# A change to a kernel

A Trainium2 kernel in Tile. Each change is traced through the code before it is run; then its result is given, and at the end why.

## The reference

~~~python
import numpy as np
import jax
import jax.numpy as jnp
def _softmax(x, axis=-1):
    return jax.nn.softmax(x, axis=axis)
def _gelu(x):
    return jax.nn.gelu(x, approximate=True)
def _silu(x):
    return jax.nn.silu(x)
def _sigmoid(x):
    return jax.nn.sigmoid(x)
def _layernorm(x, axis=-1, eps=1e-05):
    m = jnp.mean(x, axis=axis, keepdims=True)
    v = jnp.var(x, axis=axis, keepdims=True)
    return (x - m) / jnp.sqrt(v + eps)
def _scatter_add(tgt, idx, src, axis=0):
    return tgt.at[idx].add(src)
def _segment_sum(src, seg, n):
    return jax.ops.segment_sum(src, seg, n)
kernel_name = 'mk_prb_d1_jaxref_r4_628b53'
def setup_inputs(seed: int=0):
    np.random.seed(seed)
    _w = jnp.asarray
    def _L0_attn_setup():
        import jax, jax.numpy as jnp
        import numpy as np
        import math
        E = 512
        H = 16
        D = E // H
        def _alibi_slopes(n):
            def pow2_slopes(n):
                start = 2 ** (-2 ** (-(math.log2(n) - 3)))
                return [start * start ** i for i in range(n)]
            if math.log2(n).is_integer():
                return pow2_slopes(n)
            c = 2 ** math.floor(math.log2(n))
            return pow2_slopes(c) + _alibi_slopes(2 * c)[::2][:n - c]
        def _alibi_bias(seq_len):
            slopes = jnp.asarray(_alibi_slopes(H), dtype=jnp.float32)
            pos = jnp.arange(seq_len)
            rel = jnp.abs(pos[None, :] - pos[:, None]).astype(jnp.float32)
            return -slopes[:, None, None] * rel[None, :, :]
        key = jax.random.key(seed)
        ks = jax.random.split(key, 5)
        B, S = (2, 512)
        scale = 1.0 / math.sqrt(E)
        x = jax.random.normal(ks[0], (B, S, E), dtype=jnp.float32)
        Wq = jax.random.normal(ks[1], (E, E), dtype=jnp.float32) * scale
        Wk = jax.random.normal(ks[2], (E, E), dtype=jnp.float32) * scale
        Wv = jax.random.normal(ks[3], (E, E), dtype=jnp.float32) * scale
        Wo = jax.random.normal(ks[4], (E, E), dtype=jnp.float32) * scale
        z = jnp.zeros((E,), dtype=jnp.float32)
        return {'x': x, 'Wq': Wq, 'bq': z, 'Wk': Wk, 'bk': z, 'Wv': Wv, 'bv': z, 'Wo': Wo, 'bo': z}
    _L0_attn_in = _L0_attn_setup()
    def _L0_ffn_setup():
        import jax, jax.numpy as jnp
        import numpy as np
        TOP_K = 2
        key = jax.random.key(seed)
        k1, k2, k3, k4 = jax.random.split(key, 4)
        B, S, H, I, E = (2, 256, 512, 352, 8)
        hidden_states = jax.random.normal(k1, (B, S, H), dtype=jnp.float32)
        gate_w = jax.random.normal(k2, (E, H), dtype=jnp.float32) * (1.0 / np.sqrt(H))
        w1 = jax.random.normal(k3, (E, 2 * I, H), dtype=jnp.float32) * (1.0 / np.sqrt(H))
        w2 = jax.random.normal(k4, (E, H, I), dtype=jnp.float32) * (1.0 / np.sqrt(I))
        return {'hidden_states': hidden_states, 'gate_w': gate_w, 'w1': w1, 'w2': w2}
    _L0_ffn_in = _L0_ffn_setup()
    _d = {'L0_attn_x': _L0_attn_in['x'], 'L0_attn_Wq': _L0_attn_in['Wq'], 'L0_attn_bq': _L0_attn_in['bq'], 'L0_attn_Wk': _L0_attn_in['Wk'], 'L0_attn_bk': _L0_attn_in['bk'], 'L0_attn_Wv': _L0_attn_in['Wv'], 'L0_attn_bv': _L0_attn_in['bv'], 'L0_attn_Wo': _L0_attn_in['Wo'], 'L0_attn_bo': _L0_attn_in['bo'], 'L0_ffn_gate_w': _L0_ffn_in['gate_w'], 'L0_ffn_w1': _L0_ffn_in['w1'], 'L0_ffn_w2': _L0_ffn_in['w2']}
    _x0 = _d['L0_attn_x']
    _d['L0_attn_x'] = jax.random.normal(jax.random.fold_in(jax.random.key(seed), 1), (4, 1024, 512), dtype=_x0.dtype)
    del _x0
    return _d
def reference(L0_attn_x, L0_attn_Wq, L0_attn_bq, L0_attn_Wk, L0_attn_bk, L0_attn_Wv, L0_attn_bv, L0_attn_Wo, L0_attn_bo, L0_ffn_gate_w, L0_ffn_w1, L0_ffn_w2):
    def _L0_attn_ref(x, Wq, bq, Wk, bk, Wv, bv, Wo, bo):
        import jax, jax.numpy as jnp
        import numpy as np
        import math
        E = 512
        H = 16
        D = E // H
        def _alibi_slopes(n):
            def pow2_slopes(n):
                start = 2 ** (-2 ** (-(math.log2(n) - 3)))
                return [start * start ** i for i in range(n)]
            if math.log2(n).is_integer():
                return pow2_slopes(n)
            c = 2 ** math.floor(math.log2(n))
            return pow2_slopes(c) + _alibi_slopes(2 * c)[::2][:n - c]
        def _alibi_bias(seq_len):
            slopes = jnp.asarray(_alibi_slopes(H), dtype=jnp.float32)
            pos = jnp.arange(seq_len)
            rel = jnp.abs(pos[None, :] - pos[:, None]).astype(jnp.float32)
            return -slopes[:, None, None] * rel[None, :, :]
        B, S, _ = x.shape
        def proj(W, b):
            return (x @ W.T + b).reshape(B, S, H, D).transpose(0, 2, 1, 3)
        q = proj(Wq, bq)
        k = proj(Wk, bk)
        v = proj(Wv, bv)
        scores = jnp.einsum('bhqd,bhkd->bhqk', q, k) / math.sqrt(D)
        causal = jnp.triu(jnp.ones((S, S), dtype=bool), k=1)
        scores = jnp.where(causal[None, None], -jnp.inf, scores)
        scores = scores + _alibi_bias(S)[None]
        probs = jax.nn.softmax(scores, axis=-1)
        out = jnp.einsum('bhqk,bhkd->bhqd', probs, v)
        out = out.transpose(0, 2, 1, 3).reshape(B, S, E)
        return out @ Wo.T + bo
    def _L0_ffn_ref(hidden_states, gate_w, w1, w2):
        import jax, jax.numpy as jnp
        import numpy as np
        TOP_K = 2
        B, S, H = hidden_states.shape
        E = gate_w.shape[0]
        T = B * S
        x = hidden_states.reshape(T, H)
        logits = jnp.einsum('th,eh->te', x, gate_w)
        probs = jax.nn.softmax(logits, axis=-1)
        topw, sel = jax.lax.top_k(probs, TOP_K)
        topw = topw / jnp.sum(topw, axis=-1, keepdims=True)
        combine = jnp.zeros((T, E), dtype=x.dtype).at[jnp.arange(T)[:, None], sel].add(topw)
        gate_up = jnp.einsum('th,eoh->eto', x, w1)
        g, u = jnp.split(gate_up, 2, axis=-1)
        act = jax.nn.silu(g) * u
        expert_out = jnp.einsum('eti,ehi->eth', act, w2)
        out = jnp.einsum('eth,te->th', expert_out, combine)
        return out.reshape(B, S, H)
    x = L0_attn_x
    xn = _layernorm(x, axis=-1)
    x = x + _L0_attn_ref(xn, L0_attn_Wq, L0_attn_bq, L0_attn_Wk, L0_attn_bk, L0_attn_Wv, L0_attn_bv, L0_attn_Wo, L0_attn_bo) + _L0_ffn_ref(xn, L0_ffn_gate_w, L0_ffn_w1, L0_ffn_w2)
    return x
_drawn_inputs = setup_inputs
def setup_inputs(seed=0):
    import zlib
    import numpy as np
    out = dict(_drawn_inputs(seed))
    spreads = {'L0_attn_bq': (0.0, 0.389),
     'L0_attn_bk': (0.0, 0.8),
     'L0_attn_bv': (0.0, 0.1),
     'L0_attn_bo': (0.0, 0.1)}
    factors = {}
    for name, (base, spread) in spreads.items():
        noise = np.random.default_rng([zlib.crc32(name.encode()), seed]).standard_normal(out[name].shape)
        drawn = base * np.exp(spread * noise) if base else spread * noise
        out[name] = jnp.asarray(drawn.astype(out[name].dtype))
    for name, factor in factors.items():
        out[name] = (out[name] * factor).astype(out[name].dtype)
    return out
~~~

## The kernel

This version passes the check below. Parts that the changes do not touch are left out, as marked.

~~~python
import math
from contextlib import ExitStack
import concourse.bass as bass
import concourse.tile as tile
from concourse import mybir
from concourse.masks import make_identity
from concourse._compat import with_exitstack
F32 = mybir.dt.float32
BF16 = mybir.dt.bfloat16
U32 = mybir.dt.uint32
AF = mybir.ActivationFunctionType
ALU = mybir.AluOpType
PSUM = bass.MemoryType.PSUM
P = 128
EPS = 1e-5
MASKED = 1e30
HUGE = 3e38
def alibi_slopes(n):
    start = 2 ** (-(2 ** (-(math.log2(n) - 3))))
    return [start * start**i for i in range(n)]
@with_exitstack
def kernel_body(
# ... lines 23 to 38 left out
):
    nc = tc.nc
    T, E = x.shape
    S = T // B
    H = 16
    D = E // H
    HC = P // D
    NC = E // P
    NT = T // P
    ST = S // P
    QB = 512
    NQ = S // QB
    QT = QB // P
    NE = gateT.shape[1]
    FI = w2T.shape[1]
    slopes = alibi_slopes(H)
    const = ctx.enter_context(tc.tile_pool(name="const", bufs=1))
    dram = ctx.enter_context(tc.tile_pool(name="dram", bufs=1, space=bass.MemoryType.DRAM))
    LG = 4
    xn_d = [dram.tile([P, NC, LG * P], F32, name=f"xn_d{g}") for g in range(NT // LG)]
    xr_d = dram.tile([T, E], F32, name="xr_d")
    o_d = [dram.tile([P, NC, QB], F32, name=f"o_d{g}") for g in range(NT // QT)]
    ident = const.tile([P, P], F32, tag="ident", name="ident")
    identb = const.tile([P, P], BF16, tag="identb", name="identb")
    TOP = 2
    BLK = P
    HALF = BLK // 2
    PURE = T * TOP // BLK - (NE - 1)
    NBLK = PURE + (2 * (NE - 1) + NE) // 2
    ys_d = dram.tile([NBLK * BLK, E], F32, name="ys_d")
    slot = const.tile([P, TOP, NT], U32, tag="slot", name="slot")
    share = const.tile([P, NT, TOP], F32, tag="share", name="share")
    token = const.tile([P, NBLK], U32, tag="token", name="token")
    eid = const.tile([P, PURE + 2 * (NBLK - PURE)], U32, tag="eid", name="eid")
    ident = const.tile([P, P], F32, tag="ident", name="ident")
    identb = const.tile([P, P], BF16, tag="identb", name="identb")
    eps = const.tile([P, 1], F32, tag="eps", name="eps")
# ... lines 76 to 78 left out
    bq_sb = const.tile([P, NC], F32, tag="bq", name="bq_sb")
    bk_sb = const.tile([P, NC], F32, tag="bk", name="bk_sb")
    bv_sb = const.tile([P, NC], F32, tag="bv", name="bv_sb")
    bo_sb = const.tile([P, E], F32, tag="bo", name="bo_sb")
    def load_consts():
        nc.sync.dma_start(bq_sb, bq.rearrange("(c p) -> p c", p=P))
        nc.sync.dma_start(bk_sb, bk.rearrange("(c p) -> p c", p=P))
        nc.sync.dma_start(bv_sb, bv.rearrange("(c p) -> p c", p=P))
        nc.sync.dma_start(bo_sb, bo.partition_broadcast(P))
    qscale = const.tile([P, NC], F32, tag="qscale", name="qscale")
    def set_qscale():
        for h in range(H):
            p0 = (h % HC) * D
            nc.gpsimd.memset(
                qscale[p0 : p0 + D, h // HC : h // HC + 1], -1.0 / (math.sqrt(D) * slopes[h])
            )
    with ExitStack() as actx:
        wp = actx.enter_context(tc.tile_pool(name="wp", bufs=1))
        qkv = actx.enter_context(tc.tile_pool(name="qkv", bufs=1))
        sp = actx.enter_context(tc.tile_pool(name="sp", bufs=2))
        hctx = ExitStack()
        banks = {
            "ring": hctx.enter_context(tc.tile_pool(name="ps_h", bufs=7, space=PSUM)),
            "routing": hctx.enter_context(tc.tile_pool(name="ps_r", bufs=1, space=PSUM)),
        }
        def bank(shape, dtype, name):
            return banks["ring"].tile(shape, dtype, tag="s", name=name)
        INV = 3 + P // D
        NK = ST
        def set_attention():
            rel = wp.tile([P, S], F32, tag="rel", name="rel")
# ... lines 110 to 125 left out
            place = wp.tile([P, NK], F32, tag="place", name="place")
# ... lines 127 to 133 left out
            slope_sb = wp.tile([P, H], F32, tag="slope", name="slope_sb")
            kbias = wp.tile([P, H, NK], F32, tag="kbias", name="kbias")
# ... lines 136 to 138 left out
            qplace = wp.tile([P, QT, HC], F32, tag="qplace", name="qplace")
# ... lines 140 to 146 left out
            quarter = wp.tile([P, P], BF16, tag="quarter", name="quarter")
            nc.gpsimd.memset(quarter, 1.0)
            ones_b = wp.tile([P, P], BF16, tag="ones_b", name="ones_b")
# ... lines 150 to 163 left out
            pick_inv = wp.tile([P, P], BF16, tag="pick_inv", name="pick_inv")
# ... lines 165 to 169 left out
            for k in range(2):
                t3 = wp.tile([P, QT, HC, D], BF16, tag=f"terms{k}", name=f"terms{k}")
# ... lines 172 to 176 left out
        wv_sb = wp.tile([P, NC, E], F32, tag="wv", name="wv_sb")
        wo_sb = wp.tile([P, NC, E], F32, tag="wo", name="wo_sb")
        def load_wv():
            nc.sync.dma_start(wv_sb, wvT.rearrange("(i p) o -> p i o", p=P))
        def load_wo():
            nc.sync.dma_start(wo_sb, woT.rearrange("(i p) o -> p i o", p=P))
        every_row = wp.tile([P, NC, P], F32, tag="bv_rows", name="bv_rows")
        def project_bias():
            ps = bank([P, E], F32, name="pbv")
            for c in range(NC):
                nc.tensor.matmul(
                    ps,
                    lhsT=every_row[:, c, :],
                    rhs=wo_sb[:, c, :],
                    start=(c == 0),
                    stop=(c == NC - 1),
                )
            return ps
        units = [(b, c) for b in range(B) for c in range(NC)]
        xnT, qs, ks, vs, oTs, mTs = {}, {}, {}, {}, {}, {}
        lctx = ExitStack()
        ln = lctx.enter_context(tc.tile_pool(name="ln", bufs=2))
        def once(name, shape, dtype=F32):
            return ln.tile(shape, dtype, tag=name, name=name, bufs=1)
        def after_norm(name, shape, dtype=F32):
            return ln.tile(shape, dtype, tag="xg", name=name, bufs=XG)
        gate_sb = once("gate", [P, NC, D])
        nc.gpsimd.memset(gate_sb, 0.0)
        def load_gate():
            nc.sync.dma_start(gate_sb[:, :, :NE], gateT.rearrange("(c p) n -> p c n", p=P))
        top = const.tile([P, NT, 8], F32, tag="top8", name="top8")
# ... lines 208 to 213 left out
        NP = NT // 2
        XG, XZ = 5, 6
        def pair_rows(d, p):
            return d[2 * p * P : 2 * (p + 1) * P, :].rearrange("(n p) e -> p n e", p=P)
        def load_pair(p, split=()):
            if XG <= p < XG + XZ:
                t = sp.tile([P, S], F32, tag="z", name=f"xz{p}", bufs=XZ)
                t = t.rearrange("p (n e) -> p n e", n=2)
            else:
                t = ln.tile([P, 2, E], F32, tag="xg", name=f"xg{p}", bufs=XG)
# ... lines 224 to 230 left out
        def xt(t):
            return pairs[t // 2][:, t % 2, :]
        def norm_stats(g):
            mv = ln.tile([P, LG, 2], F32, tag="mv", name=f"mv{g}")
            for n in range(LG):
                stats = ln.tile([P, 6], F32, tag="stats", name=f"stats{g}_{n}")
                nc.vector.bn_stats(stats, xt(g * LG + n))
                nc.vector.bn_aggr(mv[:, n, :], stats)
            rstd = ln.tile([P, LG, 1], F32, tag="rstd", name=f"rstd{g}")
            mvs[g], rstds[g] = mv, rstd
        def norm_root(g):
            nc.scalar.activation(rstds[g], mvs[g][:, :, 1:2], AF.Sqrt, bias=eps)
        def norm_rows(g):
            mv, rstd = mvs.pop(g), rstds.pop(g)
            nc.vector.reciprocal(rstd, rstd)
            shift = ln.tile([P, 1], F32, tag="shift", name=f"shift{g}")
# ... lines 247 to 258 left out
        def norm_first():
            mv = ln.tile([P, LG, 2], F32, tag="mv", name="mv0")
            rstd = ln.tile([P, LG, 1], F32, tag="rstd", name="rstd0")
            def stats_(n):
                stats = ln.tile([P, 6], F32, tag="stats", name=f"stats0_{n}")
                nc.vector.bn_stats(stats, xt(n))
                nc.vector.bn_aggr(mv[:, n, :], stats)
                nc.scalar.activation(rstd[:, n, :], mv[:, n, 1:2], AF.Sqrt, bias=eps)
            def rows(n):
                r, m = rstd[:, n, :], mv[:, n, 0:1]
                nc.vector.reciprocal(r, r)
                if n % 2 == 0:
                    nc.vector.tensor_scalar(xt(n), xt(n), m, r, ALU.subtract, ALU.mult)
                    return
                shift = ln.tile([P, 1], F32, tag="shift", name=f"shift0_{n}")
                nc.vector.scalar_tensor_tensor(shift, m, -1.0, r, ALU.mult, ALU.mult)
                nc.scalar.activation(xt(n), xt(n), AF.Identity, bias=shift, scale=r)
# ... lines 276 to 280 left out
        def norm_turn(g):
            b, s = g // NQ, g % NQ
            if b == 0:
                xT = qkv.tile([P, NC, QB], F32, tag="xnT", name=f"xnT_{b}_{s}", bufs=2)
                xnT[b, s] = xT
            else:
                xT = ln.tile([P, NC, QB], F32, tag="xT", name=f"xT{g}", bufs=2)
# ... lines 288 to 299 left out
        def norm_gate(g):
# ... lines 301 to 313 left out
            lgT = ln.tile([P, LG * P], F32, tag="lgT", name=f"lgT{g}", bufs=1)
            nc.scalar.copy(lgT, plg)
            lgTs[g] = lgT
        def norm_top(g):
# ... lines 318 to 327 left out
            logits = ln.tile([P, LG, NE], F32, tag="logits", name=f"logits{g}")
# ... lines 329 to 333 left out
        NB = T // BLK
        def set_route():
            def ramp(name, n, step=1, channel=0):
                t = once(name, [P, n])
                nc.gpsimd.iota(
                    t,
                    pattern=[[step, n]],
                    base=0,
                    channel_multiplier=channel,
                    allow_small_or_imprecise_dtypes=True,
                )
                return t
# ... lines 346 to 369 left out
        psum = banks["routing"].tile([P, QB], F32, tag="o", name="routing")
        COLS = NBLK
# ... lines 372 to 377 left out
        def norm_pick(g):
            ts = slice(g * LG, (g + 1) * LG)
            idf = ln.tile([P, LG, TOP], F32, tag="idf", name=f"idf{g}")
# ... lines 381 to 393 left out
        def norm_rank(g):
            ts = slice(g * LG, (g + 1) * LG)
            for w, of in ((before, picked), (every, ahead_)):
                nc.tensor.matmul(
                    p_rank[:, ts, :].rearrange("p t e -> p (t e)"),
                    lhsT=w,
                    rhs=of[:, ts, :].rearrange("p t e -> p (t e)"),
                    start=(w is before),
                    stop=(w is every),
                    skip_group_check=True,
                )
        def count_pairs():
            nc.tensor.matmul(
                p_count, lhsT=every, rhs=ahead_[:, NT, :], start=True, stop=True, skip_group_check=True
            )
        def route():
            def prefix(src, n, name):
                d, k = 1, 0
                while d < n:
                    dst = once(f"{name}{k % 2}", list(src.shape))
                    nc.vector.tensor_copy(dst[..., :d], src[..., :d])
                    nc.vector.tensor_tensor(dst[..., d:], src[..., d:], src[..., : n - d], ALU.add)
                    src, d, k = dst, 2 * d, k + 1
                return src
            def small(name, n=NE):
                return once(name, [P, n])
# ... lines 420 to 455 left out
            def every_tile(v):
                return v.unsqueeze(1).to_broadcast([P, NT, NE])
# ... lines 458 to 476 left out
            NH = 2 * (NBLK - PURE)
# ... lines 478 to 495 left out
            CH = 8
            made = []
            def fill_table():
                t0, place_, both = made.pop(0)
                for k in range(TOP * CH):
                    nc.tensor.matmul(
                        ptab,
                        lhsT=place_[:, k // CH, k % CH, :],
                        rhs=both[:, k // CH, k % CH].rearrange("p v c -> p (v c)"),
                        start=(t0 == 0 and k == 0),
                        stop=(t0 + CH == NT and k == TOP * CH - 1),
                        skip_group_check=True,
                    )
            for t0 in range(0, NT, CH):
# ... lines 510 to 517 left out
                both = ln.tile([P, TOP, CH, 2, COLS], BF16, tag="xT", name=f"both{t0}", bufs=2)
# ... lines 519 to 548 left out
            ex = const.tile([P, NT, 1], F32, tag="ex", name="ex")
# ... lines 550 to 554 left out
        def load_x(b):
            for s in range(NQ):
                t = qkv.tile([P, NC, QB], F32, tag="xnT", name=f"xnT_{b}_{s}", bufs=2)
                nc.sync.dma_start(t, xn_d[b * NQ + s])
                xnT[b, s] = t
        wqks = {}
        def load_wqk(name, b, c):
            if (name, b, c) in wqks:
                return
            t = wp.tile([P, NC, P], F32, tag="wqk", name=f"w{name}_{b}_{c}", bufs=3)
            w = (wqT if name == "q" else wkT)[:, c * P : (c + 1) * P]
            nc.sync.dma_start(t, w.rearrange("(i p) o -> p i o", p=P))
            wqks[name, b, c] = t
        def qk_pieces(b, c):
# ... lines 569 to 573 left out
            def piece(which, s):
                ps = bank([P, QB], F32, name=f"p{which}_{b}_{c}_{s}")
                for i in range(NC):
                    nc.tensor.matmul(
                        ps,
                        lhsT=ws[which][:, i, :],
                        rhs=xnT[b, s][:, i, :],
                        start=(i == 0),
                        stop=(i == NC - 1),
                    )
                dst = qkv.tile([P, QB], F32, tag=which, name=f"{which}_{b}_{c}_{s}", bufs=5)
                if which == "q" and c < 2 and b == 0:
                    nc.scalar.activation(
                        dst,
                        ps,
                        AF.Identity,
                        bias=bqs[:, c : c + 1],
                        scale=qscale[:, c : c + 1],
                    )
                    qs[b, c, s] = dst
                elif which == "q":
                    nc.vector.tensor_scalar(
                        dst, ps, bq_sb[:, c : c + 1], qscale[:, c : c + 1], ALU.add, ALU.mult
                    )
                    qs[b, c, s] = dst
                else:
                    nc.scalar.activation(dst, ps, AF.Identity, bias=bk_sb[:, c : c + 1])
                    ks[b, c, s] = dst
            return [lambda w=w, s=s: piece(w, s) for s in range(NQ) for w in "qk"]
        def v_pieces(b):
            def piece(t):
                ps = bank([P, E], F32, name=f"pv_{b}_{t}")
                for i in range(NC):
                    nc.tensor.matmul(
                        ps,
                        lhsT=xnT[b, t // QT][:, i, (t % QT) * P : (t % QT + 1) * P],
                        rhs=wv_sb[:, i, :],
                        start=(i == 0),
                        stop=(i == NC - 1),
                    )
                v = qkv.tile([P, E], F32, tag="v", name=f"v_{b}_{t}", bufs=12)
                if b == 0:
                    nc.scalar.copy(v, ps)
                else:
                    nc.vector.tensor_copy(v, ps)
                vs[b, t] = v
            return [lambda t=t: piece(t) for t in range(ST)]
        FCH = [(f, min(P, FI - f)) for f in range(0, FI, P)]
        NF = len(FCH)
        w1r = w1T.rearrange("n (c p) f -> n p c f", p=P)
        NH_F = FI // P
        EH = E // 2
        def expert_pieces():
# ... lines 627 to 633 left out
            def mixed(k):
                return k >= PURE
            def w1_tile(name):
                return phase["ex"].tile([P, 2, FI], F32, tag="w1", name=f"w1_{name}", bufs=6)
            def w2_tile(name):
                return phase["ex"].tile([P, E], F32, tag="w2", name=f"w2_{name}", bufs=4)
# ... lines 640 to 658 left out
            def load_two(k, gu, c):
                for i, e in enumerate(es[k]):
                    w = w1_tile(f"{k}_{gu}_{c}_{i}")
                    nc.sync.dma_start(
                        w,
                        w1r[bass.ds(e, 1), :, c : c + 2, gu * FI : (gu + 1) * FI].rearrange(
                            "o p c f -> p (o c) f"
                        ),
                    )
                    for d in range(2):
                        w1s[k, gu, c + d, i] = w[:, d, :]
# ... lines 670 to 700 left out
            def load_rows(k):
                if k is None:
                    return
                r = phase["ex"].tile([P, E], F32, tag="xs", name=f"xs_{k}", bufs=3)
                nc.gpsimd.indirect_dma_start(
                    out=r[:, :],
                    out_offset=None,
                    in_=xr_d[:, :],
                    in_offset=bass.IndirectOffsetOnAxis(ap=token[:, k : k + 1], axis=0),
                )
                rows[k] = r
            def turn(k):
                if k is None:
                    return
                xsT[k] = phase["ex"].tile([P, NC, P], F32, tag="xsT", name=f"xsT_{k}", bufs=2)
                ps = bank([P, NC, P], F32, name=f"pxs_{k}")
                r = rows.pop(k)
                for c in range(NC):
                    nc.tensor.transpose(ps[:, c, :], r[:, c * P : (c + 1) * P], ident)
                nc.vector.tensor_copy(xsT[k], ps)
            def strips(ps, tokens, ws, **flags):
                for q in range(P // D):
                    cols = slice(q * D, (q + 1) * D)
                    nc.tensor.matmul(
                        ps[cols, :],
                        lhsT=tokens[:, cols],
                        rhs=ws[q * D // HALF],
                        skip_group_check=True,
                        **flags,
                    )
            def half_up(k, gu):
                ps = bank([P, FI], F32, name=f"p{('gate', 'up')[gu]}_{k}")
                for c in range(NC):
                    if mixed(k):
                        strips(
                            ps,
                            xsT[k][:, c, :],
                            [w1s.pop((k, gu, c, i)) for i in range(2)],
                            start=(c == 0),
                            stop=(c == NC - 1),
# ... lines 741 to 750 left out
            def gate(k):
                turn_act(lead.get(k))
                ps = half_up(k, 0)
                if mixed(k):
                    load_two(k, 1, 2)
                th = phase["ex"].tile([P, FI], F32, tag="th", name=f"th_{k}", bufs=2)
                nc.scalar.activation(th, ps, AF.Tanh, scale=0.5)
                nc.vector.scalar_tensor_tensor(th, th, 1.0, ps, ALU.add, ALU.mult)
                acts[k] = th
            def up(k):
                ps = half_up(k, 1)
                th = acts[k]
                acts[k] = phase["ex"].tile([P, FI], F32, tag="act", name=f"act_{k}", bufs=2)
                nc.vector.scalar_tensor_tensor(acts[k], th, 0.5, ps, ALU.mult, ALU.mult)
                load_w1(follow.get(k))
                turn(follow.get(k))
            def turn_act(k):
                if k is None:
                    return
                ps = bank([P, NF, P], F32, name=f"pact_{k}")
                a = acts.pop(k)
                for f, (f0, m) in enumerate(FCH):
                    nc.tensor.transpose(ps[:m, f, :], a[:, f0 : f0 + m], ident)
                actT[k] = phase["ex"].tile([P, NF, P], F32, tag="actT", name=f"actT_{k}", bufs=2)
# ... lines 775 to 779 left out
            def down(k, part=None):
                cols = slice(0, E) if part is None else slice(part * EH, (part + 1) * EH)
                n = cols.stop - cols.start
                y = bank([P, n], F32, name=f"ye_{k}_{part}")
                a = actT[k]
                for f, (_, m) in enumerate(FCH):
                    flags = dict(start=(f == 0), stop=(f == NF - 1))
                    if part is None:
                        nc.tensor.matmul(y, lhsT=a[:m, f, :], rhs=w2s.pop((k, f))[:m, :], **flags)
                    else:
                        ws = [w2s.pop((k, part, f, i))[:m, :] for i in range(2)]
                        strips(y, a[:m, f, :], ws, **flags)
                if not part:
                    ys[k] = phase["ex"].tile([P, E], F32, tag="ye", name=f"yr_{k}", bufs=2)
                r = ys[k]
                nc.vector.tensor_tensor(r[:, cols], y, bo_sb[:, cols], ALU.add)
                if part == 0:
                    load_w2(k, 1)
                    return
                nc.sync.dma_start(ys_d[k * BLK : (k + 1) * BLK, :], r)
                load_w2(follow.get(k))
            def begin():
                load_w1(blocks[0])
                load_w2(blocks[0])
                for k in blocks[:3]:
                    load_rows(k)
            pieces = [(0.0, begin), (0.6, lambda: turn(blocks[0]))]
            for k in blocks:
                pieces.append((2.9, lambda k=k: gate(k)))
                ups = [(2.9, lambda k=k: up(k))]
                rows_ = (0.0, lambda k=k: load_rows(ahead_of.get(k)))
                j = lead.get(k)
                if j is None:
                    downs = []
                elif mixed(j):
                    downs = [(1.5, lambda j=j, part=part: down(j, part)) for part in range(2)]
                else:
                    downs = [(2.8, lambda j=j: down(j))]
                if mixed(k) or j is not None and mixed(j):
                    pieces += downs[:1] + ups + downs[1:]
                else:
                    pieces += ups + downs
                pieces.append(rows_)
            k = blocks[-1]
            assert not mixed(k)
            pieces += [(0.5, lambda: turn_act(k)), (2.8, lambda: down(k))]
            return pieces
        def s_width(g):
            s, j = S_GROUPS[g]
            return QB - max(j * P - s * QB, 0)
        def final_pieces(b):
            held = {}
            def load(i):
                t = b * ST + i
                xr = phase["fin"].tile([P, E], F32, tag="xr" if b < B - 1 else "held", name=f"xr{t}", bufs=4 if b < B - 1 else ST)
                nc.sync.dma_start(xr, x[t * P : (t + 1) * P, :])
                o = None
                if b < B - 1:
                    o = phase["fin"].tile([P, NC, P], F32, tag="ot", name=f"ot{t}", bufs=4)
                    cols = slice((i % QT) * P, (i % QT + 1) * P)
                    nc.sync.dma_start(o, o_d[b * NQ + i // QT][:, :, cols])
                gs = []
                for j in range(TOP):
                    g = phase["fin"].tile([P, E], F32, tag="g", name=f"g{t}_{j}", bufs=8)
                    nc.gpsimd.indirect_dma_start(
                        out=g[:, :],
                        out_offset=None,
                        in_=ys_d[:, :],
                        in_offset=bass.IndirectOffsetOnAxis(ap=slot[:, j, t : t + 1], axis=0),
                    )
                    gs.append(g)
                held[i] = xr, o, gs
            def project(t, xr, lhsTs):
                y = bank([P, E], F32, name=f"y{t}")
                for c in range(NC):
                    nc.tensor.matmul(
                        y, lhsT=lhsTs[c], rhs=wo_sb[:, c, :], start=(c == 0), stop=(c == NC - 1)
                    )
                nc.vector.tensor_tensor(xr, y, xr, ALU.add)
                nc.sync.dma_start(out[t * P : (t + 1) * P, :], xr)
            def piece(i):
                t = b * ST + i
                xr, o, gs = held[i]
                for j in range(TOP):
                    nc.vector.scalar_tensor_tensor(
                        xr, gs[j], share[:, t, j : j + 1], xr, ALU.mult, ALU.add
                    )
                if o is not None:
                    project(t, xr, [o[:, c, :] for c in range(NC)])
            def rest(i):
                cols = slice((i % QT) * P, (i % QT + 1) * P)
                project(
                    b * ST + i, held[i][0], [oTs[b, c, i // QT][:, cols] for c in range(NC)]
                )
            return load, piece, rest
        M_GROUPS = []
        for tiles in [(QT - 1,)] + [(i, ST - 2 - i) for i in range(QT, ST - 1)] + [(ST - 1,)]:
            L = (tiles[0] + 1) * P
            chunks = [[(tiles[0], k0, min(QB, L - k0), 0)] for k0 in range(0, L, QB)]
            for i in tiles[1:]:
                chunks[-1].append((i, 0, (i + 1) * P, QB - (i + 1) * P))
            M_GROUPS += chunks
        assert all(sum(n for _, _, n, _ in parts) == QB for parts in M_GROUPS)
        S_GROUPS = [(s, j) for s in range(NQ) for j in range((s + 1) * QT)]
        by_width = sorted(range(len(S_GROUPS)), key=lambda g: (s_width(g), -g))
        m_steps = sorted(by_width[len(S_GROUPS) - len(M_GROUPS) :])
        leasts, left = {}, {}
        zs = {}
        def largest(b, c, g):
            if g not in m_steps:
                return
            parts = M_GROUPS[m_steps.index(g)]
            pss = [bank([P, QB], F32, name=f"m_{b}_{c}_{g}_{h}") for h in range(HC)]
            for i, k0, n, col in sorted(parts, key=lambda p: -p[2]):
                s = i // QT
                for h in range(HC):
# ... lines 896 to 903 left out
            if parts[0][1] == 0:
                for h in range(HC):
                    zs[h] = sp.tile([P, S], F32, tag="z", name=f"z_{b}_{c}_{g}_{h}", bufs=6)
            ends = []
            for i, k0, n, col in parts:
                s = i // QT
                if s not in leasts:
                    leasts[s] = (
                        sp.tile([P, NQ, QT, HC], F32, tag="least", name=f"l_{b}_{c}_{s}"),
                        sp.tile([P, QT, HC], F32, tag="total", name=f"total_{b}_{c}_{s}"),
# ... lines 914 to 916 left out
                L = (i + 1) * P
                z0 = k0 if s > 0 or L == QB else S - L
                for h in range(HC):
                    nc.vector.tensor_tensor_reduce(
# ... lines 921 to 923 left out
                        scale=1.0,
                        scalar=HUGE if k0 == 0 else lt[:, k0 // QB - 1, i % QT, h : h + 1],
                        op0=ALU.add,
                        op1=ALU.min,
                        accum_out=lt[:, k0 // QB, i % QT, h : h + 1],
                    )
                if k0 + n == L:
                    top = sp.tile([P, HC], F32, tag="top", name=f"top_{b}_{c}_{i}", bufs=4)
# ... lines 932 to 936 left out
                    )
                    ends.append((i, L, z0 + n - L, top, leasts[s][1]))
            z = dict(zs)
            def sums(h, i, L, z0, top, total):
                nc.scalar.activation(
                    z[h][:, z0 : z0 + L],
                    z[h][:, z0 : z0 + L],
                    AF.Exp,
                    bias=top[:, h : h + 1],
                    scale=-slopes[c * HC + h],
                    accum_out=total[:, i % QT, h : h + 1],
                )
            for h in range(HC):
                for e in ends:
                    late_sums.append(lambda h=h, e=e: sums(h, *e))
            for i, *_ in ends:
                s = i // QT
                left[s] -= 1
                if left[s] == 0:
                    later.append([3, lambda s=s: finish_largest(b, c, s)])
                    later.append([5, lambda s=s: turn_largest(b, c, s)])
        later, late_sums = [], []
        def run_sums(share=1):
            for _ in range(len(late_sums) // share):
                late_sums.pop(0)()
        def run_later():
            for e in list(later):
                e[0] -= 1
                if e[0] == 0:
                    later.remove(e)
                    e[1]()
        def finish_largest(b, c, s):
            lt, total = leasts.pop(s)
            f = sp.tile([P, QT, HC, 2], F32, tag="f", name=f"f_{b}_{c}_{s}")
            nc.vector.tensor_tensor(f[:, :, :, 0], qplace, lt[:, s], ALU.subtract)
            nc.vector.reciprocal(f[:, :, :, 1], total)
            for k in range(3):
                term = terms[s % 2][:, :, :, k : k + INV + 1 : INV]
                nc.vector.tensor_copy(term, f)
                if k < 2:
                    nc.vector.tensor_tensor(f, f, term, ALU.subtract)
        def turn_largest(b, c, s):
            t3 = terms[s % 2]
            pt = bank([P, QT, P], BF16, name=f"pt_{b}_{c}_{s}")
            for i in range(QT):
                nc.tensor.transpose(
                    pt[:, i, :], t3[:, i].rearrange("p h d -> p (h d)"), identb
                )
            mT = sp.tile([P, QT, P], BF16, tag="mT", name=f"mT_{b}_{c}_{s}", bufs=3)
            nc.vector.tensor_copy(mT, pt)
            mTs[b, c, s] = mT.rearrange("p i q -> p (i q)")
        probs = {}
        def scores(b, c, g):
# ... lines 990 to 1023 left out
            for h in range(HC):
                hh = c * HC + h
                pr = sp.tile([P, QB], F32, tag="pr", name=f"pr_{b}_{c}_{g}_{h}", bufs=8)
# ... lines 1027 to 1034 left out
                if diagonal:
# ... lines 1036 to 1043 left out
                    )
                prs.append(pr)
            probs[b, c, g] = prs
        invs = {}
        def spread_inverse(b, c, s):
            ps = bank([P, QB], F32, name=f"pi_{b}_{c}_{s}")
            nc.tensor.matmul(ps, lhsT=pick_inv, rhs=mTs[b, c, s], start=True, stop=True)
            inv = sp.tile([P, QB], F32, tag="inv", name=f"inv_{b}_{c}_{s}", bufs=1)
            nc.vector.tensor_copy(inv, ps)
            invs[b, c, s] = inv
        def last_group(g):
            s, j = S_GROUPS[g]
            return j == (s + 1) * QT - 1
        def values(b, c, gs):
            s, j0 = S_GROUPS[gs[0]]
            q0 = max(j0 * P - s * QB, 0)
            o = bank([P, QB], F32, name=f"o_{b}_{c}_{gs[0]}")
            for k, g in enumerate(gs):
                j = S_GROUPS[g][1]
                q1 = max(j * P - s * QB, 0)
                prs = probs.pop((b, c, g))
                for h in range(HC):
                    col = c * P + h * D
                    nc.tensor.matmul(
# ... lines 1068 to 1070 left out
                        start=(k == 0),
                        stop=(k == len(gs) - 1),
                        skip_group_check=True,
                    )
            if j0 == 0:
                oTs[b, c, s] = sp.tile(
                    [P, QB], F32, tag="oT", name=f"oT_{b}_{c}_{s}", bufs=NC * NQ
                )
                nc.vector.tensor_copy(oTs[b, c, s], o)
                return
            oT = oTs[b, c, s]
            nc.vector.tensor_tensor(oT[:, q0:], oT[:, q0:], o[:, q0:], ALU.add)
            def divide():
                nc.vector.tensor_tensor(oT, oT, invs.pop((b, c, s)), ALU.mult)
                if b < B - 1:
                    nc.sync.dma_start(o_d[b * NQ + s][:, c, :], oT)
            if last_group(gs[-1]):
                later.append([1, divide])
        NG = len(S_GROUPS)
        assert NG >= len(M_GROUPS)
        actx.enter_context(tc.manual_schedule(engines=None))
        def route_pieces():
            stages = route()
            return [lambda: next(stages, None) for _ in range(1 + NT // 8 + 1)]
        def final_all():
            ops = [final_pieces(b) for b in range(B)]
            order = [(ops[b], i) for b in range(B - 1) for i in range(ST)]
            for i in range(ST):
                order.insert(i * B + B - 1, (ops[B - 1], i))
            ahead = 3
            def prime():
                for ops_, i in order[:ahead]:
                    ops_[0](i)
            res = [prime]
            for k, (ops_, i) in enumerate(order):
                def one(k=k, ops_=ops_, i=i):
                    if k + ahead < len(order):
                        nxt, ni = order[k + ahead]
                        nxt[0](ni)
                    ops_[1](i)
                res.append(one)
            return res, ops[B - 1][2]
        phase = {}
        def begin_experts():
            lctx.close()
            phase["ctx"] = ExitStack()
            phase["ex"] = phase["ctx"].enter_context(tc.tile_pool(name="ex", bufs=2))
        def begin_final():
            phase["ctx"].close()
            phase["fin"] = actx.enter_context(tc.tile_pool(name="fin", bufs=2))
        finals, rest = final_all()
        COL = 1.0 / QB
        PROJ, JOIN = 3.6, 1.5
        fills = [(0.0, begin_experts)] + expert_pieces() + [(0.0, begin_final), (3.0, finals[0])]
        fills += [(JOIN if k % B == B - 1 else PROJ, f) for k, f in enumerate(finals[1:])]
        fills += [(PROJ, lambda i=i: rest(i)) for i in range(QT)]
        def unit_todo(n):
            b, c = units[n]
            late = QT if c == 0 and b > 0 else 0
            early = QT if c == NC - 1 and b + 1 < B else 0
            return late + early + (2 * NQ if n + 2 < len(units) else 0)
        AV = 2
        def fixed(n, g):
            w = 0.0
            if n >= 0:
                w = 1.3 * s_width(g)
                if g % AV == 0:
                    w += sum(s_width((g - k - 1) % NG) for k in range(AV))
            return COL * (w + (QB if g in m_steps and n + 1 < len(units) else 0))
        every_fixed = [fixed(n, g) for n in range(-1, len(units)) for g in range(NG)]
        rate = (
            sum(w for w, _ in fills)
            + PROJ * sum(unit_todo(n) for n in range(len(units)))
            + sum(every_fixed)
        ) / len(every_fixed)
        spent, gap = 0.0, 0
        def fill(g, todo, count, small):
# ... lines 1148 to 1151 left out
            def done(w):
                nonlocal spent, empty
                spent += w
                if empty and w > 0:
                    if g in m_steps:
                        small()
                    empty = False
            if g not in m_steps:
                small()
            while todo and (count - len(todo) + 0.5) * NG <= count * (g + 1):
                todo.pop(0)()
                done(PROJ)
            while fills and spent + (0.0 if empty else fills[0][0] / 2) <= target:
                w, f = fills.pop(0)
                f()
                done(w)
            if empty and g in m_steps:
                small()
        load_pair(0, (nc.sync, nc.scalar))
# ... lines 1171 to 1173 left out
        bqs = const.tile([P, NC], F32, tag="bqs", name="bqs")
        iota_row, iota_col, steps, before, every = set_route()
# ... lines 1176 to 1186 left out
        GR = NT // LG
        nc.vector.memset(ahead_[:, 0, :], 0.0)
        for i in range(GR + 4):
# ... lines 1190 to 1196 left out
            if i >= 3:
                proj.pop(0)()
            if 0 <= i - 2 < GR:
                norm_gate(i - 2)
# ... lines 1201 to 1209 left out
            if i == 2:
                proj.pop(0)()
            if 1 <= i <= GR:
                norm_turn(i - 1)
# ... lines 1214 to 1219 left out
        for i, piece in enumerate(route_pieces()):
# ... lines 1221 to 1228 left out
        banks["ring"] = actx.enter_context(tc.tile_pool(name="ps", bufs=8, space=PSUM))
        for _ in range(2):
            fills.pop(0)[1]()
        for piece in proj:
# ... lines 1233 to 1259 left out
                def small():
                    run_sums(2)
                    if last_group(g):
                        spread_inverse(b, c, S_GROUPS[g][0])
                    run_later()
# ... lines 1265 to 1272 left out
def kernel(**inputs):
# ... lines 1274 to 1279 left out
    B, S, E = x.shape
    def turned(name):
        a = _np.asarray(inputs[name])
        return _np.ascontiguousarray(_np.swapaxes(a, -1, -2))
# ... lines 1284 to 1299 left out
    for name, a in laid.items():
        arrays[f"in_{name}"] = a
        args.append(
            nc.dram_tensor(f"in_{name}", a.shape, _mybir.dt.from_np(a.dtype), kind="ExternalInput").ap()
        )
    args.append(nc.dram_tensor("out_0", (B * S, E), F32, kind="ExternalOutput").ap())
# ... lines 1306 to 1310 left out
~~~

## The check

Each version is built for the chip and then run in the instruction-level simulator with its race detector on. The run must end, and the outputs must be finite and agree with the reference within bounds. A version can fail by a data race, a semaphore race, a deadlock, NaN or inf, wrong values, a read of memory that it has not written, or a refusal by the build. The simulator fills memory that was never written with NaN and refuses most reads of bytes that still belong to an earlier tile. Tile gives a tile its slot at its first write; tiles of one tag take their slots in the order in which the code first writes them, while other ready work may be reordered; a deadlock over slots is found when the kernel is built.

## Change 1, to the kernel above

~~~diff
--- before.py
+++ after.py
@@ -829,16 +829,25 @@
             return QB - max(j * P - s * QB, 0)
         def final_pieces(b):
             held = {}
-            def load(i):
+            def load(i, xr=None, o=None):
                 t = b * ST + i
-                xr = phase["fin"].tile([P, E], F32, tag="xr" if b < B - 1 else "held", name=f"xr{t}", bufs=4 if b < B - 1 else ST)
+                if xr is None:
+                    xr = phase["fin"].tile(
+                        [P, E],
+                        F32,
+                        tag="xr" if b < B - 1 else "held",
+                        name=f"xr{t}",
+                        bufs=4 if b < B - 1 else ST,
+                    )
                 nc.sync.dma_start(xr, x[t * P : (t + 1) * P, :])
-                o = None
                 if b < B - 1:
-                    o = phase["fin"].tile([P, NC, P], F32, tag="ot", name=f"ot{t}", bufs=4)
+                    if o is None:
+                        o = phase["fin"].tile([P, NC, P], F32, tag="ot", name=f"ot{t}", bufs=4)
                     cols = slice((i % QT) * P, (i % QT + 1) * P)
                     nc.sync.dma_start(o, o_d[b * NQ + i // QT][:, :, cols])
-                gs = []
+                held[i] = xr, o
+            def gather(i):
+                t = b * ST + i
                 for j in range(TOP):
                     g = phase["fin"].tile([P, E], F32, tag="g", name=f"g{t}_{j}", bufs=8)
                     nc.gpsimd.indirect_dma_start(
@@ -847,8 +856,7 @@
                         in_=ys_d[:, :],
                         in_offset=bass.IndirectOffsetOnAxis(ap=slot[:, j, t : t + 1], axis=0),
                     )
-                    gs.append(g)
-                held[i] = xr, o, gs
+                    held[i] += (g,)
             def project(t, xr, lhsTs):
                 y = bank([P, E], F32, name=f"y{t}")
                 for c in range(NC):
@@ -856,22 +864,27 @@
                         y, lhsT=lhsTs[c], rhs=wo_sb[:, c, :], start=(c == 0), stop=(c == NC - 1)
                     )
                 nc.vector.tensor_tensor(xr, y, xr, ALU.add)
+            def store(t, xr):
                 nc.sync.dma_start(out[t * P : (t + 1) * P, :], xr)
             def piece(i):
+                xr, o = held[i][:2]
+                if o is not None:
+                    project(b * ST + i, xr, [o[:, c, :] for c in range(NC)])
+            def join(i):
                 t = b * ST + i
-                xr, o, gs = held[i]
+                xr, o, *gs = held[i]
                 for j in range(TOP):
                     nc.vector.scalar_tensor_tensor(
                         xr, gs[j], share[:, t, j : j + 1], xr, ALU.mult, ALU.add
                     )
                 if o is not None:
-                    project(t, xr, [o[:, c, :] for c in range(NC)])
+                    store(t, xr)
             def rest(i):
+                t = b * ST + i
                 cols = slice((i % QT) * P, (i % QT + 1) * P)
-                project(
-                    b * ST + i, held[i][0], [oTs[b, c, i // QT][:, cols] for c in range(NC)]
-                )
-            return load, piece, rest
+                project(t, held[i][0], [oTs[b, c, i // QT][:, cols] for c in range(NC)])
+                store(t, held[i][0])
+            return load, gather, piece, join, rest, held
         M_GROUPS = []
         for tiles in [(QT - 1,)] + [(i, ST - 2 - i) for i in range(QT, ST - 1)] + [(ST - 1,)]:
             L = (tiles[0] + 1) * P
@@ -1099,17 +1112,42 @@
                 order.insert(i * B + B - 1, (ops[B - 1], i))
             ahead = 3
             def prime():
-                for ops_, i in order[:ahead]:
-                    ops_[0](i)
-            res = [prime]
-            for k, (ops_, i) in enumerate(order):
-                def one(k=k, ops_=ops_, i=i):
-                    if k + ahead < len(order):
-                        nxt, ni = order[k + ahead]
+                o = qkv.tile([P, NC, QB], F32, tag="xnT", name="ot_first", bufs=2)
+                xr = wp.tile([P, NC, E], F32, tag="wv", name="xr_first")
+                for n, (op, i) in enumerate(order[:ahead]):
+                    op[0](i, xr[:, n, :], o[:, :, n * P : (n + 1) * P])
+            waiting, unjoined = list(range(len(order))), list(range(len(order)))
+            def gathered(upto):
+                while waiting and waiting[0] <= upto:
+                    op, i = order[waiting[0]]
+                    if i not in op[5]:
+                        return
+                    waiting.pop(0)
+                    op[1](i)
+            def begin():
+                gathered(1)
+            def late(k):
+                back = (len(order) - 1 - k) // 2
+                return min(back, 3)
+            res = [prime, lambda: order[0][0][2](order[0][1]), begin]
+            for k, (op, i) in enumerate(order):
+                def join(upto):
+                    while unjoined and unjoined[0] <= upto:
+                        m = unjoined.pop(0)
+                        order[m][0][3](order[m][1])
+                def one(k=k, op=op, i=i):
+                    join(k - max(late(k), 1))
+                    if ahead <= k + ahead - 1 < len(order):
+                        nxt, ni = order[k + ahead - 1]
                         nxt[0](ni)
-                    ops_[1](i)
+                    gathered(min(k + 2, unjoined[0] + 3))
+                    if k > 0:
+                        op[2](i)
+                    join(k - late(k))
+                    if k + 1 == len(order):
+                        assert not waiting and not unjoined
                 res.append(one)
-            return res, ops[B - 1][2]
+            return res, ops[B - 1][4]
         phase = {}
         def begin_experts():
             lctx.close()
@@ -1120,9 +1158,12 @@
             phase["fin"] = actx.enter_context(tc.tile_pool(name="fin", bufs=2))
         finals, rest = final_all()
         COL = 1.0 / QB
-        PROJ, JOIN = 3.6, 1.5
-        fills = [(0.0, begin_experts)] + expert_pieces() + [(0.0, begin_final), (3.0, finals[0])]
-        fills += [(JOIN if k % B == B - 1 else PROJ, f) for k, f in enumerate(finals[1:])]
+        PROJ, JOIN = 3.6, 0.6
+        fills = [(0.0, begin_experts)] + expert_pieces()
+        fills.insert(len(fills) - 4, (0.0, finals[0]))
+        fills.insert(len(fills) - 1, (PROJ, finals[1]))
+        fills += [(0.0, begin_final), (0.0, finals[2]), (0.0, finals[3])]
+        fills += [(JOIN if k % B == B - 2 else PROJ, f) for k, f in enumerate(finals[4:])]
         fills += [(PROJ, lambda i=i: rest(i)) for i in range(QT)]
         def unit_todo(n):
             b, c = units[n]
~~~

### Trace

1. Hunks in the diff's order.
 - `load` takes an optional `xr` and `o`, and stores `held[i] = xr, o`.
 - The gathers move into `gather(i)`, which appends to `held[i]`. Tag "g", 8 bufs, unchanged.
 - `project` loses its output DMA, which becomes `store`.
 - `piece` now only projects. The new `join` adds the two gathered rows and stores. `rest` projects and stores. The return is a 6-tuple.
 - `prime` takes one tile of tag "xnT" (`qkv`, 2 bufs) and one of tag "wv" (`wp`, 1 buf). `gathered`, `begin`, `late` and `one` are new.
 - `fills` puts `finals[0]` and `finals[1]` inside the expert pieces and changes the weights.

2. Constants: B=4, ST=8, NC=4, NQ=2, QT=4, NT=32, E=512, TOP=2. `order` has 32 entries. `order.insert(i * B + B - 1, ...)` puts the last batch at 3, 7, ..., 31, so entries 0, 1, 2 are (batch 0, tiles 0, 1, 2).

3. Tuple indices: load 0, gather 1, piece 2, join 3, rest 4, held 5. Uses are `op[0]`, `op[5]`, `op[1]`, `order[0][0][2]`, `[3]`, `op[2]` and `ops[B - 1][4]`. All match. `held[i] += (g,)` changes a dict entry, so no local binding is missing.

4. Shapes in `prime`. `xr_first` is [128, 4, 512] F32, the shape of `wv_sb`. `xr[:, n, :]` for n=0..2 is [128, 512], the shape of 128 rows of `x`. `ot_first` is [128, 4, 512], and `o[:, :, n * P : (n + 1) * P]` is [128, 4, 128]. Its source `o_d[0][:, :, cols]` with i=0..2 has the same shape. The projection reads `o[:, c, :]`, [128, 128], all written by that DMA, so no unwritten byte is read. Neither tag grows.

5. Does `prime` take those slots while `wv_sb` or batch 3's `xnT` still has readers to come? A later reader could give a slot deadlock. `unit_todo` prices the work: batch 3's V pieces fall in units 11 (early, c=3) and 12 (late, c=0), and projections for unit n+2 run during n while `n + 2 < len(units)`, so the last are in unit 13.

6. Time of `prime`, from the weights. NBLK = 57 + 11 = 68. Experts: 68*5.8 + 57*2.8 + 11*3.0 + 1.1 = 588.1. Finals: 3.6 + 23*3.6 + 8*0.6 = 91.2; rests 14.4. Fill total is 693.7.
 Todo is 80*3.6 = 288. The group widths sum to 4608 columns = 9 QB, so fixed is 16*(1.3*9 + 9) = 331.2, plus 16*9 = 144 for the nine m steps. The sum 1456.9 over 204 steps gives 7.14 a step, 85.7 a unit.

7. Units 14 and 15 have no todo; their fixed parts are 29.7 and 20.7, leaving 56.0 + 65.0 = 121.0 for fills. `fills.insert(len(fills) - 4, ...)` places `prime` before the second-last block's last `down`, the rows step, `turn_act` and the final `down`. From `prime` onward 91.2 + 14.4 + about 6.1 = 111.7 remain. So `prime` falls about 9 fill units into unit 14, near its third group. The todo loop meets its last condition at 42 <= 4*(g+1), so g=10 of unit 13. A fill can run ahead by at most its weight, 2.9 or 3.6, so the margin holds. The target line of `fill` is left out; nothing printed contradicts this estimate.

8. Is the first projection early for its data? `finals[1]` is inserted at `len(fills) - 1`, after `prime` and before the last `down`. It reads `o_d[0]`, written during batch 0's divides, and `wo_sb`, already used by `project_bias`. It needs no `ys_d`. It uses no `fin` pool, which is not open yet; `prime` supplies both tiles, so `phase["fin"]` is not touched. Closed.

9. Do gathers start before all of `ys_d` is written? `begin` follows `begin_final`, which follows the last `down` and its store. `ys_d` is a DRAM tile, so Tile orders the gather after the stores by a semaphore. That wait matters: the Trainium skill's DMA page says two DMAs are not ordered by sharing a queue, only by the completion semaphore.

10. Walk of `one`.
 - Before: `gathered(1)` gathers 0 and 1 (4 g tiles).
 - k=0: late 3; `3 <= 2` is false, no load; gather 2 (6 tiles); no piece, since it ran already.
 - k=1: load 3, gather up to min(3, 3) = 3 (8 tiles, the limit); piece 1.
 - k=2: load 4; gather limit 3; piece 2.
 - k=3: join 0 comes first, freeing two; load 5; gather 4; piece 3 does nothing, as its `o` is None.
 - k=16: join 13, load 18, gather up to 17, piece 16.
 The bound `unjoined[0] + 3` keeps four entries, eight g tiles, and every join precedes the gather that reuses its slot.

11. Does "xr" with 4 bufs overflow now that stores wait for the join? At step k the unjoined entries after loading are k-2..k+2, five in a row, at least one of which is last-batch with tag "held". So at most four use "xr". "ot" is freed at the piece, which is sooner. "held" has 8 bufs for 8 tiles. No cycle.

12. Last trips. k=25: late 3, join 22. k=26: late 2, joins 23 and 24, both gathered. k=28: late 1, join up to 27; load 30. k=29: load 31. k=30: late 0, join 29, gather 31, piece 30, join 30. k=31: no load, join 31. Each join finds two g tiles and, except for batch 3, a projection emitted earlier. The assert holds: both lists are empty.

13. Values. Batch 0..2: x + projection + the two shares, stored once after the join. Batch 3: x + shares, then `rest` adds the projection and stores. Only the order of fp32 additions differs. `rest` comes after all of `finals`, so its `held[i][0]` is joined. The `oTs[3, c, 0]` it reads finish at about g=5 of unit 15, while the rests take the last three steps or so. The store calls for tiles 4 to 7 of batch 3 are in lines left out, and `rest` keeps its signature.

14. Engine legality: the adds are VectorE with one PSUM input and one SBUF input; gathers and plain DMAs touch only SBUF and DRAM. The PSUM bank of `project` is still evacuated by the add right after its matmuls.

15. Weighing: no fault stands. The riskiest new access is `prime` writing the "xnT" and "wv" slots; it is closed by `2 * NQ if n + 2 < len(units)` with the fill arithmetic, which puts it past the last projection, by about three groups. The unseen target line leaves a little doubt. The forecast is a pass.

Verdict before the run: it passes the check (chance of passing: 88 in 100).

### Result

The version passed the check. It also gave the right result on a Trainium2 chip.

## Why change 1 passed

A near version gave wrong values:

~~~text
output 0 (4, 1024, 512): relative error 5.287e-02 (under 2e-2 is asked for); farthest at (2, 955, 45): -0.396207332611084 for -1.9235919713974
~~~

From that version to this one:

~~~diff
--- before.py
+++ after.py
@@ -1132,14 +1132,17 @@
             res = [prime, lambda: order[0][0][2](order[0][1]), begin]
             for k, (op, i) in enumerate(order):
-                def one(k=k, op=op, i=i):
-                    while unjoined and unjoined[0] <= k - late(k):
+                def join(upto):
+                    while unjoined and unjoined[0] <= upto:
                         m = unjoined.pop(0)
                         order[m][0][3](order[m][1])
+                def one(k=k, op=op, i=i):
+                    join(k - max(late(k), 1))
                     if ahead <= k + ahead - 1 < len(order):
                         nxt, ni = order[k + ahead - 1]
                         nxt[0](ni)
-                    gathered(min(k + 2, k + 3 - (k - unjoined[0]) if unjoined else len(order)))
+                    gathered(min(k + 2, unjoined[0] + 3))
                     if k > 0:
                         op[2](i)
+                    join(k - late(k))
                     if k + 1 == len(order):
                         assert not waiting and not unjoined
~~~

The easiest break is the order of `piece` and `join`. `piece` adds the attention projection into `xr`; `join` adds the two shares and, for batches 0 to 2, calls `store`. The store is the only write of that tile to `out`, so the projection must be emitted first. That rule comes from the code.

`late(k)` is 1 or more up to k=29, but `(31 - 30) // 2` is 0 at k=30. Here `join(k - max(late(k), 1))` stops at entry 29, `op[2](i)` projects entry 30, and `join(k - late(k))` then stores it.

The near version ran one loop, `unjoined[0] <= k - late(k)`, ahead of `op[2](i)`. At k=30 it joined and stored entry 30 before its projection; the later projection reached `xr` but no second store. Entry 30 is batch 2, tile 7, rows 896 to 1023. The message's farthest point, (2, 955, 45), lies there. At k=31 late is also 0, but `piece` does nothing when `o` is None, and `rest` or code left out finishes batch 3.

The `gathered` bound is the same number in both versions wherever `unjoined` is not empty, so the moved join explains the error.

The trace in hindsight. The forecast was right. Step 12 decided it: "piece 30, join 30", with "a projection emitted earlier".

Step 12 is false in "k=30: late 0, join 29, gather 31": at k=29 `unjoined[0]` is 29, the bound is min(31, 32) = 31, and entry 31 has just been loaded, so it is gathered at k=29. Six g tiles are then held.

Step 1 is false where it lists `one` among the names that "are new": `final_all` already had a `one`, and the diff rewrites it.

Step 14 is false for `join` in "the adds are VectorE with one PSUM input": its `scalar_tensor_tensor` reads `gs[j]` and `xr`, both SBUF.

The sums of steps 6 and 7 recount correctly, but they assume that each block has its downs and rest on the left-out target line of `fill`. The pass settles that doubt for this schedule. Step 15 named `prime` as riskiest; the near run failed at the join order instead.

To carry over. When a change splits an accumulate-and-store into pieces run at a varying lag, evaluate the lag at the last trips and check that at lag 0 every addition is still emitted before the one store.
